# A change to a kernel

A Trainium2 kernel in Tile for eight cores. Each change is traced through the code before it is run; then its result is given, and at the end why.

## The inputs

From the reference program:

~~~python
kernel_name = 'mk_decoder_postln_d1_seqx_r4_f38077'
~~~

The reference program's inputs, by name, type and shape, before any split over the cores:

~~~text
x: bfloat16 [1, 2048, 256]
ctx_768: bfloat16 [1, 1601, 192]
L0_attn_Wr: bfloat16 [1024, 256]
L0_attn_br: bfloat16 [1024]
L0_attn_Wk: bfloat16 [1024, 256]
L0_attn_bk: bfloat16 [1024]
L0_attn_Wv: bfloat16 [1024, 256]
L0_attn_bv: bfloat16 [1024]
L0_attn_Wo: bfloat16 [256, 1024]
L0_attn_bo: bfloat16 [256]
L0_attn_time_decay: bfloat16 [1024]
L0_attn_U: bfloat16 [1024]
L0_xattn_ln1_g: bfloat16 [256]
L0_xattn_ln1_b: bfloat16 [256]
L0_xattn_ln2_g: bfloat16 [192]
L0_xattn_ln2_b: bfloat16 [192]
L0_xattn_Wq: bfloat16 [256, 256]
L0_xattn_bq: bfloat16 [256]
L0_xattn_Wk: bfloat16 [192, 256]
L0_xattn_bk: bfloat16 [256]
L0_xattn_Wv: bfloat16 [192, 256]
L0_xattn_bv: bfloat16 [256]
L0_xattn_Wo: bfloat16 [256, 256]
L0_xattn_bo: bfloat16 [256]
L0_ffn_w1: bfloat16 [1024, 256]
L0_ffn_conv_w: bfloat16 [1024, 1, 3]
L0_ffn_conv_b: bfloat16 [1024]
L0_ffn_w2: bfloat16 [256, 1024]
~~~

## The kernel

This version passes the check below. Parts that the changes do not touch are left out, as marked.

~~~python
import math
import concourse.tile as tile
from concourse import bass, mybir
from concourse.masks import make_identity
AF = mybir.ActivationFunctionType
ALU = mybir.AluOpType
AX = mybir.AxisListType
F32 = mybir.dt.float32
BF = mybir.dt.bfloat16
F16 = mybir.dt.float16
CORES = ("core_a", "core_b", "hbm")
EPS = 1e-5
_E = math.exp(-1.0 / 12.0)
EPS_R = _E / 2.0
EPS_K = _E + 0.3 * 1.0 / 11.0
EPS_V = _E
E_LO = math.exp(-20.0)
E_HI = math.exp(10.0)
RND = 1536.0
def input_shard_spec():
    return {
        "L0_ffn_w1": (CORES, None),
        "L0_ffn_conv_w": (CORES, None, None),
        "L0_ffn_w2": (None, CORES),
    }
def kernel(tc, ins, outs):
    nc = tc.nc
    G = [list(range(8))]
    v, a, g, pe, sp = nc.vector, nc.scalar, nc.gpsimd, nc.tensor, nc.sync
    x_in = ins["x"][0]
    ctx = ins["ctx_768"][0]
    S = 1601
    ET = mybir.EngineType
    with tc.sbuf_pool(name="sb", bufs=1) as sb, tc.psum_pool(name="ps", bufs=8) as psp, tc.manual_schedule(
        engines={ET.PE, ET.DVE, ET.Activation, ET.SP, ET.Pool}
    ):
        def st(shape, dt, name):
            return sb.tile(shape, dt, name=name)
        def bank(shape, dt=F32):
            return psp.tile(shape, dt, name="b", tag="b")
        why = "pid < 8, and the factor (pid < 6) keeps the rows inside the context"
        pid_a = a.partition_id()
        x_nat = st([128, 2, 256], BF, "x_nat")
# ... lines 44 to 47 left out
        rows = st([64, 1024], BF, "rows")
        v.memset(rows[:], 0.0)
        row = lambda n: ins[n][:].unsqueeze(0)
        a.preload_act_table_set("exp_and_others")
        a.dma_start(out=x_nat[:], in_=x_in[bass.ds(pid_a * 256, 256), :].rearrange("(i p) c -> p i c", p=128))
        wkT = st([128, 2, 1024], BF, "wkT")
        wvT = st([128, 2, 1024], BF, "wvT")
        wrT = st([128, 2, 1024], BF, "wrT")
        woT = st([128, 8, 256], BF, "woT")
        wq = st([128, 2, 256], BF, "wq")
        wqT = st([128, 2, 256], BF, "wqT")
        wkxT = st([128, 2, 256], BF, "wkxT")
        wvxT = st([128, 2, 192], BF, "wvxT")
        wvx = st([128, 2, 256], BF, "wvx")
        wox = st([128, 2, 256], BF, "wox")
        sp.dma_start(out=rows[0:64:32, :], in_=row("L0_attn_bk").to_broadcast([2, 1024]))
        sp.dma_start(out=rows[1:64:32, :], in_=row("L0_attn_U").to_broadcast([2, 1024]))
        sp.dma_start_transpose(out=wkT[:], in_=ins["L0_attn_Wk"][:, :])
        sp.dma_start_transpose(out=wvT[:], in_=ins["L0_attn_Wv"][:, :])
        sp.dma_start_transpose(out=wrT[:], in_=ins["L0_attn_Wr"][:, :])
        sp.dma_start_transpose(out=woT[:], in_=ins["L0_attn_Wo"][:, :])
        wkx = st([96, 2, 256], BF, "wkx")
        sp.dma_start(out=wq[:], in_=ins["L0_xattn_Wq"][:, :].rearrange("(c p) n -> p c n", p=128))
        sp.dma_start(out=wkx[:], in_=ins["L0_xattn_Wk"][:, :].rearrange("(c p) n -> p c n", p=96))
        sp.dma_start(out=wvx[:, 0, :], in_=ins["L0_xattn_Wv"][0:128, :])
        sp.dma_start(out=wvx[0:64, 1, :], in_=ins["L0_xattn_Wv"][128:192, :])
        sp.dma_start(out=wox[:], in_=ins["L0_xattn_Wo"][:, :].rearrange("(c p) n -> p c n", p=128))
        idb = st([128, 128], BF, "idb")
        make_identity(nc, idb[:])
        ioi = st([64, 256], mybir.dt.int32, "ioi")
        g.iota(ioi[:], pattern=[[1, 256]], base=-255, channel_multiplier=0)
        iop = st([64, 1], mybir.dt.int32, "iop")
        g.iota(iop[:], pattern=[[1, 1]], base=0, channel_multiplier=1)
        g.dma_start(out=rows[2:64:32, :], in_=row("L0_attn_time_decay").to_broadcast([2, 1024]))
        g.dma_start(out=rows[3:64:32, :], in_=row("L0_attn_time_decay").to_broadcast([2, 1024]))
        g.dma_start(out=rows[4:64:32, :], in_=row("L0_attn_bv").to_broadcast([2, 1024]))
        pid_g = g.partition_id()
        c_nat = st([128, 2, 192], BF, "c_nat")
        def crows(full, last):
            val = (pid_g < 6) * (pid_g * 256 + (full - last)) + last
            return nc.s_assert_within(val, 0, last, skip_runtime_bounds_check_because=why)
        vecA = st([8, 128], BF, "vecA")
        vecB = st([12, 128], BF, "vecB")
        col = lambda n, lo, k: ins[n][lo : lo + k * 128].rearrange("(r c) -> r c", c=128)
        g.dma_start(out=vecA[0:8, :], in_=col("L0_attn_br", 0, 8))
        g.dma_start(out=c_nat[0:65, 0, :], in_=ctx[bass.ds(crows(0, 1536), 65), :])
        g.dma_start(out=c_nat[65:128, 0, :], in_=ctx[bass.ds(crows(65, 1538), 63), :])
        g.dma_start(out=c_nat[:, 1, :], in_=ctx[bass.ds(crows(128, 1473), 128), :])
        w1s = st([128, 256], BF, "w1s")
        w2s = st([128, 2, 128], BF, "w2s")
        cws = st([128, 3], BF, "cws")
        g.dma_start(out=w1s[:], in_=ins["L0_ffn_w1"][:, :])
        g.dma_start(out=w2s[:], in_=ins["L0_ffn_w2"][:, :].rearrange("(c p) h -> p c h", p=128))
        g.dma_start(out=cws[:], in_=ins["L0_ffn_conv_w"][:, :, :].rearrange("h o k -> h (o k)"))
        dup = lambda n: ins[n][128:192].unsqueeze(0).to_broadcast([2, 64])
        g.dma_start(out=vecB[0:2, :], in_=col("L0_xattn_ln1_g", 0, 2))
        g.dma_start(out=vecB[2:4, :], in_=col("L0_xattn_ln1_b", 0, 2))
        g.dma_start(out=vecB[4:6, :], in_=col("L0_xattn_bq", 0, 2))
        g.dma_start(out=vecB[6:8, :], in_=col("L0_xattn_bv", 0, 2))
        g.dma_start(out=vecB[8:9, :], in_=col("L0_xattn_ln2_g", 0, 1))
        g.dma_start(out=vecB[9:10, :].rearrange("o (r c) -> o r c", r=2), in_=dup("L0_xattn_ln2_g").unsqueeze(0))
        g.dma_start(out=vecB[10:11, :], in_=col("L0_xattn_ln2_b", 0, 1))
        g.dma_start(out=vecB[11:12, :].rearrange("o (r c) -> o r c", r=2), in_=dup("L0_xattn_ln2_b").unsqueeze(0))
        tri = st([128, 256], BF, "tri")
        g.memset(tri[:], 1.0)
        g.affine_select(
            out=tri[:], in_=tri[:], pattern=[[1, 256]], compare_op=ALU.is_gt, fill=0.0, base=0, channel_multiplier=-1
        )
        brow = st([1, 1536], BF, "brow")
        sp.dma_start(out=brow[:, 0:256], in_=row("L0_attn_bo"))
        sp.dma_start(out=brow[:, 256:512], in_=row("L0_xattn_bo"))
        sp.dma_start(out=brow[:, 512:1536], in_=row("L0_ffn_conv_b"))
        ones = st([128, 512], BF, "ones")
        v.memset(ones[:], 1.0)
        scratch = bank([128, 512])
        def spin(n, w=376):
            for _ in range(n):
                pe.matmul(scratch[:, 72 : 72 + w], lhsT=ones[:, 0:128], rhs=ones[:, 0:w], start=True, stop=True)
        spin(7)
        idh = st([128, 128], F16, "idh")
        v.tensor_copy(idh[:], idb[:])
        ones32 = st([128, 128], F32, "ones32")
# ... lines 130 to 173 left out
        xr = st([128, 2, 256], BF, "xr")
        def interp(o, e, lo, hi):
            v.scalar_tensor_tensor(o[:, :, lo:hi], xd[:, :, lo:hi], float(e), xT[:, :, bass.ds(xo + (2 + lo), hi - lo)], op0=ALU.mult, op1=ALU.add)
# ... lines 177 to 183 left out
        eu = st([128, 2, 1024], BF, "eu")
        ee = st([128, 2, 1024], BF, "ee")
        vv = st([128, 2, 1024], BF, "vv")
        ev = st([128, 2, 1024], BF, "ev")
        euv = st([128, 2, 1024], BF, "euv")
        bsl = [slice(0, 512), slice(512, 1024)]
        tsl = [slice(0, 128), slice(128, 256)]
        zk, zv = {}, {}
        def k_mm(i):
            for b in range(2):
                zk[i, b] = bank([128, 512])
                for c in range(2):
                    pe.matmul(zk[i, b][:], lhsT=xk[:, c, tsl[i]], rhs=wkT[:, c, bsl[b]], start=(c == 0), stop=False)
            for b in range(2):
                r = slice(32 * b, 32 * b + 5)
                pe.matmul(zk[i, b][:], lhsT=lk[r, :], rhs=rows[r, bsl[b]], start=False, stop=True)
        def w_mm(i):
            for b in range(2):
                r = slice(32 * b, 32 * b + 5)
                pe.matmul(zk[i, b][:], lhsT=lw[r, tsl[i]], rhs=rows[r, bsl[b]], start=False, stop=True, skip_group_check=True)
        def v_mm(i):
            for b in range(2):
                zv[i, b] = bank([128, 512])
                for c in range(2):
                    pe.matmul(zv[i, b][:], lhsT=xv[:, c, tsl[i]], rhs=wvT[:, c, bsl[b]], start=(c == 0), stop=False)
            for b in range(2):
                r = slice(32 * b, 32 * b + 5)
                pe.matmul(zv[i, b][:], lhsT=lv[r, :], rhs=rows[r, bsl[b]], start=False, stop=True)
        def clip(t, i):
            v.tensor_scalar(t[:, i, :], t[:, i, :], E_HI, E_LO, op0=ALU.min, op1=ALU.max)
        cst = st([128, 2, 6], F32, "cst")
        cmv = st([128, 2, 2], F32, "cmv")
        cve = st([128, 2], F32, "cve")
        crs = st([128, 2], F32, "crs")
        tots = st([128, 18], F32, "tots")
        hbr = st([128, 8], F32, "hbr")
        pcol = scratch[:, 480:488].bitcast(BF)[:, 0:8]
        k_mm(0)
        for b in range(2):
            a.activation(eu[:, 0, bsl[b]], zk[0, b][:], AF.Exp)
        k_mm(1)
        pe.transpose(pcol, vecA[:], idb[0:8, 0:8])
        for b in range(2):
            a.activation(eu[:, 1, bsl[b]], zk[1, b][:], AF.Exp)
        v_mm(0)
        for i in range(2):
            v.bn_stats(cst[:, i, :], c_nat[:, i, :])
        for i in range(2):
            v.bn_aggr(cmv[:, i, :], cst[:, i, :])
        clip(eu, 0)
        v.tensor_scalar(cve[:], cmv[:, :, 1], EPS, None, op0=ALU.add)
        v.tensor_scalar(hbr[:], pcol, 0.5, None, op0=ALU.mult)
        g.tensor_tensor(crs[:], cve[:], neghalf[:], op=ALU.pow)
        w_mm(0)
        w_mm(1)
        a.copy(vv[:, 0, bsl[0]], zv[0, 0][:])
        v_mm(1)
        for i in range(2):
            for b in range(2):
                a.activation(ee[:, i, bsl[b]], zk[i, b][:], AF.Exp)
        for b in range(2):
            a.copy(vv[:, 1, bsl[b]], zv[1, b][:])
        interp(xr, EPS_R, 0, 256)
        clip(eu, 1)
        v.tensor_copy(vv[:, 0, bsl[1]], zv[0, 1][:])
        v.tensor_reduce(tots[:, 16:17], w1s[:], axis=AX.X, op=ALU.add, apply_absolute_value=True)
        v.tensor_reduce(tots[:, 17:18], w2s[:].rearrange("p c h -> p (c h)"), axis=AX.X, op=ALU.add, apply_absolute_value=True)
        clip(ee, 0)
        v.tensor_tensor(ev[:, 0, :], ee[:, 0, :], vv[:, 0, :], op=ALU.mult)
        clip(ee, 1)
        v.tensor_tensor(ev[:, 1, :], ee[:, 1, :], vv[:, 1, :], op=ALU.mult)
        xc = st([128, 2, 256], BF, "xc")
        for i in range(2):
            v.tensor_scalar(xc[:, i, 0:192], c_nat[:, i, :], cmv[:, i, 0:1], crs[:, i : i + 1], op0=ALU.subtract, op1=ALU.mult)
        v.tensor_copy(xc[:, :, 192:256], xc[:, :, 128:192])
        sig = st([128, 8, 256], BF, "sig")
        for j2 in range(4):
            z = bank([128, 2, 256])
            for h in range(2):
                j = j2 * 2 + h
                for c in range(2):
                    pe.matmul(z[:, h, :], lhsT=wrT[:, c, j * 128 : (j + 1) * 128], rhs=xr[:, c, :], start=(c == 0), stop=(c == 1))
            for h in range(2):
                j = j2 * 2 + h
                a.activation(sig[:, j, :], z[:, h, :], AF.Tanh, bias=hbr[:, j : j + 1], scale=0.5)
        tot_all = st([128, 8, 18], F32, "tot_all")
        ctxT_all = st([128, 8, 512], BF, "ctxT_all")
        vp_all = st([128, 8, 514], BF, "vp_all")
        w1_all = st([128, 8, 768], BF, "w1_all")
        w2_all = st([128, 8, 256], BF, "w2_all")
        hl_all = st([128, 8, 4], BF, "hl_all")
        fin_all = [st([128, 8, 256], BF, "fin_all%d" % i) for i in range(2)]
        ptot = scratch[:, 464:480]
        for q, src in ((1, ee), (0, ev)):
            for j in range(8):
                for i in range(2):
                    pe.matmul(
                        ptot[:, q * 8 + j : q * 8 + j + 1], lhsT=src[:, i, j * 128 : (j + 1) * 128], rhs=ones[:, 0:1],
                        start=(i == 0), stop=(i == 1),
                    )
        v.tensor_copy(tots[:, 0:16], ptot)
        pwq = bank([128, 2, 256], BF)
        pwk = bank([128, 2, 192], BF)
        pwv = bank([128, 2, 192], BF)
        for e in range(2):
            es_ = slice(e * 128, (e + 1) * 128)
            for c in range(2):
                pe.transpose(pwv[:, e, c * 128 : c * 128 + (128, 64)[c]], wvx[0 : (128, 64)[c], c, es_], idb[0 : (128, 64)[c], 0 : (128, 64)[c]])
        a.copy(wvxT[:], pwv[:])
        for e in range(2):
            es_ = slice(e * 128, (e + 1) * 128)
            for c in range(2):
                pe.transpose(pwq[:, e, c * 128 : (c + 1) * 128], wq[:, c, es_], idb[:])
                pe.transpose(pwk[:, e, c * 96 : (c + 1) * 96], wkx[:, c, es_], idb[0:96, 0:96])
        a.copy(wkxT[:, :, 0:192], pwk[:])
        a.copy(wkxT[:, :, 192:256], pwk[:, :, 128:192])
        a.copy(wqT[:], pwq[:])
        a.preload_act_table_set("natural_log_exp_and_others")
        with tc.collective(
            replica_groups=G,
            shared_outs=[tot_all[:], ctxT_all[:], vp_all[:], w1_all[:], w2_all[:], hl_all[:], fin_all[0][:], fin_all[1][:]],
            sems=8,
        ) as cc:
            def allgather(dst, src, k):
                inc = cc.remote_dma_broadcast_einops(dst[:], src, remote_sem=cc.sems[k], repeat="R p f -> S p R f")
                cc.wait_inc(cc.sems[k], inc, acquire=[dst[:]])
            allgather(tot_all, tots[:], 0)
            ab = []
            def ab_mm(j):
                js = slice(j * 128, (j + 1) * 128)
                t = bank([128, 2, 256])
                ab.append(t)
                for q, (s1, s2) in enumerate(((ev, euv), (ee, eu))):
                    pe.matmul(t[:, q, :], lhsT=s1[:, 0, js], rhs=tri[:], start=True, stop=False)
                    pe.matmul(t[:, q, 128:256], lhsT=s1[:, 1, js], rhs=tri[:, 0:128], start=False, stop=False)
                    pe.matmul(t[:, q, 0:128], lhsT=s2[:, 0, js], rhs=idb[:], start=False, stop=False)
                    pe.matmul(t[:, q, 128:256], lhsT=s2[:, 1, js], rhs=idb[:], start=False, stop=True)
            cols = st([128, 12], F32, "cols")
            colb = st([128, 12], BF, "colb")
            ctxT = st([128, 2, 256], BF, "ctxT")
            wvo = st([128, 2, 256], BF, "wvo")
            tv = st([128, 4], BF, "tv")
            bvo = st([1, 256], BF, "bvo")
            mw = st([128, 2, 256], BF, "mw")
            g2s = st([128, 2], F32, "g2s")
            us = st([128, 2], F32, "us")
            tmp = st([128, 16, 8], F32, "tmp")
            base = st([128, 16], F32, "base")
            wsum = st([128, 2], F32, "wsum")
            G1, B1, BQ, BV, G2, B2 = 0, 2, 4, 6, 8, 10
            v.tensor_tensor(euv[:, 0, :], eu[:, 0, :], vv[:, 0, :], op=ALU.mult)
            v.tensor_tensor(euv[:, 1, :], eu[:, 1, :], vv[:, 1, :], op=ALU.mult)
            pcb = scratch[:, 488:500].bitcast(BF)[:, 0:12]
            pe.transpose(pcb, vecB[:], idb[0:12, 0:12])
            pw = bank([128, 2, 256])
            for e in range(2):
                pe.matmul(pw[:, 0, :], lhsT=wvxT[:, e, 0:128], rhs=wox[:, e, :], start=(e == 0), stop=(e == 1))
            for e in range(2):
                pe.matmul(pw[0:64, 1, :], lhsT=wvxT[:, e, 128:192], rhs=wox[:, e, :], start=(e == 0), stop=(e == 1))
            pct = bank([128, 2, 256], BF)
            for i in range(2):
                for c in range(2):
                    pe.transpose(pct[:, c, i * 128 : (i + 1) * 128], xc[:, i, c * 128 : (c + 1) * 128], idb[:])
            v.tensor_copy(cols[:], pcb)
            v.tensor_copy(colb[:], pcb)
            v.tensor_copy(ctxT[:], pct[:])
            allgather(ctxT_all, ctxT[:].rearrange("p c k -> p (c k)"), 1)
            for j in range(4):
                ab_mm(j)
            v.tensor_scalar(
                sig[:].rearrange("p j t -> p (j t)"), sig[:].rearrange("p j t -> p (j t)"), 0.5, 0.5, op0=ALU.mult, op1=ALU.add
            )
            v.tensor_tensor(
                tmp[:], tot_all[:, :, 0:16].rearrange("p r f -> p f r"), mask[:].unsqueeze(1).to_broadcast([128, 16, 8]), op=ALU.mult
            )
            v.tensor_reduce(base[:], tmp[:], axis=AX.X, op=ALU.add)
            v.tensor_reduce(wsum[:], tot_all[:, :, 16:18].rearrange("p r f -> p f r"), axis=AX.X, op=ALU.add)
            v.tensor_scalar(wvo[:, 0, :], pw[:, 0, :], cols[:, G2 : G2 + 1], None, op0=ALU.mult)
            v.tensor_scalar(wvo[0:64, 1, :], pw[0:64, 1, :], cols[0:64, G2 + 1 : G2 + 2], None, op0=ALU.mult)
            lnB = st([128, 8, 256], F32, "lnB")
            rB = st([128, 8, 256], BF, "rB")
            rs = st([128, 8, 256], BF, "rs")
            P = st([128, 8, 256], BF, "P")
            po = [None]
            def wo_mm(j):
                for i in range(2):
                    pe.matmul(
                        po[0][:, i, :], lhsT=P[:, j, tsl[i]], rhs=woT[:, j, :], start=False, stop=(j == 7), skip_group_check=True
                    )
            def rb_calc(j):
                for h in (j, j + 1):
                    a.activation(lnB[:, h, :], ab[h][:, 1, :], AF.Ln, bias=base[:, 8 + h : 9 + h], scale=1.0)
                a.activation(rB[:, j : j + 2, :], lnB[:, j : j + 2, :], AF.Exp, scale=-1.0)
            def p_calc(j):
                v.tensor_tensor(rs[:, j : j + 2, :], rB[:, j : j + 2, :], sig[:, j : j + 2, :], op=ALU.mult)
                for h in (j, j + 1):
                    v.scalar_tensor_tensor(P[:, h, :], ab[h][:, 0, :], base[:, h : h + 1], rs[:, h, :], op0=ALU.add, op1=ALU.mult)
            pt = scratch[:, 452:456]
            pu = scratch[:, 456:458]
            pws = scratch[:, 450:452]
            wm = st([128, 2], F32, "wm")
            wi = st([128, 2], F32, "wi")
            ab_mm(4)
            ab_mm(5)
            rb_calc(0)
            p_calc(0)
            rb_calc(2)
            for e in range(2):
                for c in range(2):
                    pe.matmul(pt[:, e : e + 1], lhsT=wq[:, c, e * 128 : (e + 1) * 128], rhs=colb[:, B1 + c : B1 + c + 1], start=(c == 0), stop=(c == 1))
                pe.matmul(pt[:, 2 + e : 3 + e], lhsT=wvx[:, 0, e * 128 : (e + 1) * 128], rhs=colb[:, B2 : B2 + 1], start=True, stop=False)
                pe.matmul(pt[:, 2 + e : 3 + e], lhsT=wvx[0:64, 1, e * 128 : (e + 1) * 128], rhs=colb[0:64, B2 + 1 : B2 + 2], start=False, stop=True)
            v.tensor_tensor(tv[:], pt, cols[:, BQ : BQ + 4], op=ALU.add)
            po[0] = bank([128, 2, 256])
            for i in range(2):
                pe.matmul(po[0][:, i, :], lhsT=ones[0:1, 0:128], rhs=brow[:, 0:256], start=(i == 0), stop=False, skip_group_check=True)
            wo_mm(0)
            wo_mm(1)
            p_calc(2)
            rb_calc(4)
            ab_mm(6)
            ab_mm(7)
            wo_mm(2)
            wo_mm(3)
            pbv = bank([1, 256])
            for e in range(2):
                pe.matmul(pbv[:], lhsT=tv[:, 2 + e : 3 + e], rhs=wox[:, e, :], start=(e == 0), stop=False)
            pe.matmul(pbv[:], lhsT=ones[0:1, 0:1], rhs=brow[:, 256:512], start=False, stop=True)
            for c in range(2):
                for e in range(2):
                    pe.matmul(pu[:, c : c + 1], lhsT=wkxT[:, e, c * 128 : (c + 1) * 128], rhs=tv[:, e : e + 1], start=(e == 0), stop=(e == 1))
            pe.matmul(pws, lhsT=ones32[:], rhs=wsum[:], start=True, stop=True)
            pm = bank([128, 2, 256])
            for c in range(2):
                for e in range(2):
                    pe.matmul(pm[:, c, :], lhsT=wqT[:, e, c * 128 : (c + 1) * 128], rhs=wkxT[:, e, :], start=(e == 0), stop=(e == 1))
            p_calc(4)
            rb_calc(6)
            wo_mm(4)
            wo_mm(5)
            a.copy(bvo[:], pbv[:])
            v.tensor_scalar(g2s[:], cols[:, G2 : G2 + 2], 1.0 / 16.0, None, op0=ALU.mult)
            v.tensor_tensor(us[:], pu, g2s[:], op=ALU.mult)
            v.tensor_scalar(wm[:], pws, 1.0 / 262144.0, 1e-5, op0=ALU.mult, op1=ALU.max)
            v.reciprocal(wi[:], wm[:])
            p_calc(6)
            for c in range(2):
                a.activation(mw[:, c, :], pm[:, c, :], AF.Identity, scale=cols[:, G1 + c : G1 + c + 1])
            wo_mm(6)
            wo_mm(7)
            pvp = bank([128, 2, 256])
            for i in range(2):
                pe.matmul(pvp[:, i, :], lhsT=ctxT[:, 0, tsl[i]], rhs=wvo[:, 0, :], start=True, stop=False)
                pe.matmul(pvp[:, i, :], lhsT=ctxT[0:64, 1, tsl[i]], rhs=wvo[0:64, 1, :], start=False, stop=False)
                pe.matmul(pvp[:, i, :], lhsT=ones[0:1, 0:128], rhs=bvo[:], start=False, stop=True)
            a.copy(vp[:, :, 0:256], pvp[:])
            allgather(vp_all, vp[:].rearrange("p i n -> p (i n)"), 2)
            spin(8)
            def stats(r, name):
                s6 = st([128, 6], F32, name + "s6")
                mv = st([128, 2], F32, name + "mv")
                v.bn_stats(s6[:], r)
                v.bn_aggr(mv[:], s6[:])
                return mv
            cbr = st([1, 1024], BF, "cbr")
            a.activation(cbr[:], brow[:, 512:1536], AF.Identity, scale=wi[0:1, 0:1])
            x1 = st([128, 2, 256], F32, "x1")
            x1hT = [st([128, 2, 128], BF, "x1hT%d" % i) for i in range(2)]
            r1 = [st([128, 256], F32, "r1_%d" % i) for i in range(2)]
            mv1, rst1x, rst1 = [], [], []
            x1h = [st([128, 256], BF, "x1h_%d" % i) for i in range(2)]
            qT = [[st([128, 128], BF, "qT%d%d" % (i, c)) for c in range(2)] for i in range(2)]
            q1 = st([128, 256], F16, "q1")
            cwf = st([128, 3], F32, "cwf")
            q1t = st([128, 3, 256], BF, "q1t")
            vv2 = [st([128, 2], F32, "vv2_%d" % i) for i in range(2)]
            for i in range(2):
                rst1x.append(st([128, 1], F32, "rst1x%d" % i))
                rst1.append(st([128, 1], F32, "rst1%d" % i))
                v.tensor_tensor(r1[i][:], po[0][:, i, :], x_nat[:, i, :], op=ALU.add)
                mv1.append(stats(r1[i][:], "l1_%d" % i))
                v.tensor_scalar(vv2[i][:, 1:2], mv1[i][:, 1:2], 1.0 + EPS, EPS * EPS, op0=ALU.mult, op1=ALU.add)
                g.tensor_tensor(rst1x[i][:], vv2[i][:, 1:2], neghalf[:, 0:1], op=ALU.pow)
            v.tensor_scalar(q1[:], w1s[:], wi[:, 0:1], RND, op0=ALU.mult, op1=ALU.add)
            v.tensor_scalar(x1h[0][:], r1[0][:], mv1[0][:, 0:1], rst1x[0][:], op0=ALU.subtract, op1=ALU.mult)
            v.tensor_scalar(q1[:], q1[:], RND - 1.0, RND + 1.0, op0=ALU.max, op1=ALU.min)
            v.tensor_copy(cwf[:], cws[:])
            v.tensor_scalar(x1h[1][:], r1[1][:], mv1[1][:, 0:1], rst1x[1][:], op0=ALU.subtract, op1=ALU.mult)
            px1 = [bank([128, 2, 128], BF) for i in range(2)]
            for i in range(2):
                for c in range(2):
                    pe.transpose(px1[i][:, c, :], x1h[i][:, c * 128 : (c + 1) * 128], idb[:])
                a.copy(x1hT[i][:], px1[i][:])
                spin(1)
# ... lines 478 to 499 left out
            q2b = st([128, 2, 128], BF, "q2b")
            g.tensor_scalar(q2[:], w2s[:], wi[:, 1:2], RND, op0=ALU.mult, op1=ALU.add)
            g.tensor_scalar(q2[:], q2[:], RND - 1.0, RND + 1.0, op0=ALU.max, op1=ALU.min)
            g.tensor_scalar(q2b[:], q2[:], RND, None, op0=ALU.subtract)
            NCH = [512, 512, 512, S - 1536]
            NK = 13
# ... lines 506 to 508 left out
            nm = [st([128, 1], F32, "nm_%d" % i) for i in range(2)]
            tail = bank([128, 512])
            scs = [[None] * 4, [None] * 4]
            def score(i):
                for n0 in (0, 2):
                    for n in (n0, n0 + 1):
                        w = NCH[n]
                        if n < 3:
                            scs[i][n] = bank([128, 512])[:]
                            pe.matmul(
                                scs[i][n].rearrange("p (s k) -> p s k", s=2), lhsT=qT[i][0][:],
                                rhs=ctxT_all[:, 2 * n : 2 * n + 2, 0:256], start=True, stop=False,
                            )
                        else:
                            scs[i][n] = (tail if i == 0 else scratch)[:, 0:w]
                            pe.matmul(scs[i][n], lhsT=qT[i][0][:], rhs=ctxT_all[:, 6, 0:w], start=True, stop=False)
                    for n in (n0, n0 + 1):
                        w = NCH[n]
                        h = slice(64 * (n % 2), 64 * (n % 2) + 64)
                        if n < 3:
                            pe.matmul(
                                scs[i][n].rearrange("p (s k) -> p s k", s=2), lhsT=qT[i][1][h, :],
                                rhs=ctxT_all[h, 2 * n : 2 * n + 2, 256:512], start=False, stop=True,
                            )
                        else:
                            pe.matmul(scs[i][n], lhsT=qT[i][1][h, :], rhs=ctxT_all[h, 6, 256 : 256 + w], start=False, stop=True)
            def smax(i):
                for n in range(4):
                    v.reduce_max(mx4[i][:, n : n + 1], scs[i][n], axis=AX.X)
                v.tensor_reduce(nm[i][:], mx4[i][:], axis=AX.X, op=ALU.max, negate=True)
            def sexp(i):
                for n in range(4):
                    a.activation(es[i][:, n * 512 : n * 512 + NCH[n]], scs[i][n], AF.Exp, bias=nm[i][:], scale=1.0)
            score(0)
            smax(0)
# ... lines 544 to 550 left out
            def trans(i, k4):
                ks = range(4 * k4, min(4 * k4 + 4, NK))
                pp = bank([128, 4, 128], BF)
                for k in ks:
                    w = 128 if k < 12 else S - 1536
                    pe.transpose(pp[0:w, k - 4 * k4, :], es[i][:, k * 128 : k * 128 + w], idb[:])
                if k4 < 3:
                    v.tensor_copy(pT[:, 4 * k4 : 4 * k4 + 4, tsl[i]], pp[:])
                else:
                    v.tensor_copy(pT[0 : S - 1536, 12, tsl[i]], pp[0 : S - 1536, 0, :])
            def av(i, k4):
                if k4 == 0:
                    pa[i] = bank([128, 512])
                for k in range(4 * k4, min(4 * k4 + 4, NK)):
                    w = 128 if k < 12 else S - 1536
                    pe.matmul(
                        pa[i][:, 0:257], lhsT=pT[0:w, k, tsl[i]], rhs=vp_all[0:w, k // 2, (k % 2) * 257 : (k % 2) * 257 + 257],
                        start=(k == 0), stop=(k == NK - 1),
                    )
# ... lines 570 to 610 left out
            def run(*gens):
                gens = list(gens)
                while gens:
                    for t in list(gens):
                        if next(t, StopIteration) is StopIteration:
                            gens.remove(t)
# ... lines 617 to 644 left out
            def tap(i, k, last):
                for b in range(2):
                    for c in range(2):
                        pe.matmul(
                            hb[i][b][:].rearrange("p (r h) -> p r h", r=4), lhsT=x2T[:, c, i * 128 + k : i * 128 + k + 128],
                            rhs=w1v[:, 4 * b : 4 * b + 4, k * 2 + c, :], start=False, stop=(last and c == 1),
                        )
# ... lines 652 to 654 left out
            def x2t(i):
                px = bank([128, 2, 128], BF)
                for c in range(2):
                    pe.transpose(px[:, c, :], xdq[i][:, c * 128 : (c + 1) * 128], idb[:])
                v.tensor_copy(hls[:, :, i : i + 1], px[:, :, 127 * i : 127 * i + 1])
                a.copy(x2T[:, :, 1 + i * 128 : 129 + i * 128], px[:])
# ... lines 661 to 686 left out
            def silu(i):
                for b in range(2):
                    a.activation(hs[i][:, bsl[b]], hb[i][b][:], AF.Silu, scale=wm[:, 0:1])
            def hmax(i):
                for b in range(2):
                    v.tensor_reduce(mh[i][:, b : b + 1], hs[i][:, bsl[b]], axis=AX.X, op=ALU.max, apply_absolute_value=True)
            def hquant(i):
                v.tensor_scalar(mh1[i][:], mh[i][:, 0:1], mh[i][:, 1:2], 1e-5, op0=ALU.max, op1=ALU.max)
                yield
                v.tensor_scalar(dqh[i][:], mh1[i][:], 1.0 / 127.0, None, op0=ALU.mult)
                yield
                v.reciprocal(sch[i][:], dqh[i][:])
                yield
                for b in range(2):
                    v.tensor_scalar(hq[i][:, bsl[b]], hs[i][:, bsl[b]], sch[i][:], RND, op0=ALU.mult, op1=ALU.add)
                    yield
                v.tensor_tensor(dqm[i][:], dqh[i][:], wm[:, 1:2], op=ALU.mult)
                yield
            ph, pf = {}, {}
            def ht(i):
                for b in range(2):
                    ph[i, b] = bank([128, 4, 128], F16)
                    for r in range(4):
                        pe.transpose(ph[i, b][:, r, :], hq[i][:, (4 * b + r) * 128 : (4 * b + r + 1) * 128], idh[:])
            def hcopy(i):
                v.tensor_scalar(hqT[i][:, 0:4, :], ph[i, 0][:], RND, None, op0=ALU.subtract)
                a.activation(hqT[i][:, 4:8, :], ph[i, 1][:], AF.Copy, bias=-RND)
            def w2_mm(i):
                pf[i] = bank([128, 256])
                for r in range(8):
                    pe.matmul(pf[i][:], lhsT=hqT[i][:, r, :], rhs=w2_all[:, r, :], start=(r == 0), stop=(r == 7))
# ... lines 718 to 756 left out
~~~

## The check

Each version is built for the chip and then run in the instruction-level simulator with its race detector on. The run must end, and the outputs must be finite and agree with the reference within bounds. A version can fail by a data race, a semaphore race, a deadlock, NaN or inf, wrong values, a read of memory that it has not written, or a refusal by the build. The simulator fills memory that was never written with NaN and refuses most reads of bytes that still belong to an earlier tile. Tile gives a tile its slot at its first write; tiles of one tag take their slots in the order in which the code first writes them, while other ready work may be reordered; a deadlock over slots is found when the kernel is built.

## Change 1, to the kernel above

~~~diff
--- before.py
+++ after.py
@@ -61,7 +61,6 @@
         wvx = st([128, 2, 256], BF, "wvx")
         wox = st([128, 2, 256], BF, "wox")
         sp.dma_start(out=rows[0:64:32, :], in_=row("L0_attn_bk").to_broadcast([2, 1024]))
-        sp.dma_start(out=rows[1:64:32, :], in_=row("L0_attn_U").to_broadcast([2, 1024]))
         sp.dma_start_transpose(out=wkT[:], in_=ins["L0_attn_Wk"][:, :])
         sp.dma_start_transpose(out=wvT[:], in_=ins["L0_attn_Wv"][:, :])
         sp.dma_start_transpose(out=wrT[:], in_=ins["L0_attn_Wr"][:, :])
@@ -81,15 +80,15 @@
         g.dma_start(out=rows[2:64:32, :], in_=row("L0_attn_time_decay").to_broadcast([2, 1024]))
         g.dma_start(out=rows[3:64:32, :], in_=row("L0_attn_time_decay").to_broadcast([2, 1024]))
         g.dma_start(out=rows[4:64:32, :], in_=row("L0_attn_bv").to_broadcast([2, 1024]))
+        g.dma_start(out=rows[1:64:32, :], in_=row("L0_attn_U").to_broadcast([2, 1024]))
         pid_g = g.partition_id()
         c_nat = st([128, 2, 192], BF, "c_nat")
         def crows(full, last):
             val = (pid_g < 6) * (pid_g * 256 + (full - last)) + last
             return nc.s_assert_within(val, 0, last, skip_runtime_bounds_check_because=why)
-        vecA = st([8, 128], BF, "vecA")
+        brr = st([1, 1024], BF, "brr")
         vecB = st([12, 128], BF, "vecB")
         col = lambda n, lo, k: ins[n][lo : lo + k * 128].rearrange("(r c) -> r c", c=128)
-        g.dma_start(out=vecA[0:8, :], in_=col("L0_attn_br", 0, 8))
         g.dma_start(out=c_nat[0:65, 0, :], in_=ctx[bass.ds(crows(0, 1536), 65), :])
         g.dma_start(out=c_nat[65:128, 0, :], in_=ctx[bass.ds(crows(65, 1538), 63), :])
         g.dma_start(out=c_nat[:, 1, :], in_=ctx[bass.ds(crows(128, 1473), 128), :])
@@ -98,21 +97,17 @@
         cws = st([128, 3], BF, "cws")
         g.dma_start(out=w1s[:], in_=ins["L0_ffn_w1"][:, :])
         g.dma_start(out=w2s[:], in_=ins["L0_ffn_w2"][:, :].rearrange("(c p) h -> p c h", p=128))
+        g.dma_start(out=brr[:], in_=row("L0_attn_br"))
         g.dma_start(out=cws[:], in_=ins["L0_ffn_conv_w"][:, :, :].rearrange("h o k -> h (o k)"))
         dup = lambda n: ins[n][128:192].unsqueeze(0).to_broadcast([2, 64])
         g.dma_start(out=vecB[0:2, :], in_=col("L0_xattn_ln1_g", 0, 2))
         g.dma_start(out=vecB[2:4, :], in_=col("L0_xattn_ln1_b", 0, 2))
         g.dma_start(out=vecB[4:6, :], in_=col("L0_xattn_bq", 0, 2))
         g.dma_start(out=vecB[6:8, :], in_=col("L0_xattn_bv", 0, 2))
-        g.dma_start(out=vecB[8:9, :], in_=col("L0_xattn_ln2_g", 0, 1))
-        g.dma_start(out=vecB[9:10, :].rearrange("o (r c) -> o r c", r=2), in_=dup("L0_xattn_ln2_g").unsqueeze(0))
-        g.dma_start(out=vecB[10:11, :], in_=col("L0_xattn_ln2_b", 0, 1))
-        g.dma_start(out=vecB[11:12, :].rearrange("o (r c) -> o r c", r=2), in_=dup("L0_xattn_ln2_b").unsqueeze(0))
-        tri = st([128, 256], BF, "tri")
-        g.memset(tri[:], 1.0)
-        g.affine_select(
-            out=tri[:], in_=tri[:], pattern=[[1, 256]], compare_op=ALU.is_gt, fill=0.0, base=0, channel_multiplier=-1
-        )
+        sp.dma_start(out=vecB[8:9, :], in_=col("L0_xattn_ln2_g", 0, 1))
+        sp.dma_start(out=vecB[9:10, :].rearrange("o (r c) -> o r c", r=2), in_=dup("L0_xattn_ln2_g").unsqueeze(0))
+        sp.dma_start(out=vecB[10:11, :], in_=col("L0_xattn_ln2_b", 0, 1))
+        sp.dma_start(out=vecB[11:12, :].rearrange("o (r c) -> o r c", r=2), in_=dup("L0_xattn_ln2_b").unsqueeze(0))
         brow = st([1, 1536], BF, "brow")
         sp.dma_start(out=brow[:, 0:256], in_=row("L0_attn_bo"))
         sp.dma_start(out=brow[:, 256:512], in_=row("L0_xattn_bo"))
@@ -216,13 +211,10 @@
         cve = st([128, 2], F32, "cve")
         crs = st([128, 2], F32, "crs")
         tots = st([128, 18], F32, "tots")
-        hbr = st([128, 8], F32, "hbr")
-        pcol = scratch[:, 480:488].bitcast(BF)[:, 0:8]
         k_mm(0)
         for b in range(2):
             a.activation(eu[:, 0, bsl[b]], zk[0, b][:], AF.Exp)
         k_mm(1)
-        pe.transpose(pcol, vecA[:], idb[0:8, 0:8])
         for b in range(2):
             a.activation(eu[:, 1, bsl[b]], zk[1, b][:], AF.Exp)
         v_mm(0)
@@ -232,8 +224,12 @@
             v.bn_aggr(cmv[:, i, :], cst[:, i, :])
         clip(eu, 0)
         v.tensor_scalar(cve[:], cmv[:, :, 1], EPS, None, op0=ALU.add)
-        v.tensor_scalar(hbr[:], pcol, 0.5, None, op0=ALU.mult)
         g.tensor_tensor(crs[:], cve[:], neghalf[:], op=ALU.pow)
+        tri = st([128, 256], BF, "tri")
+        g.memset(tri[:], 1.0)
+        g.affine_select(
+            out=tri[:], in_=tri[:], pattern=[[1, 256]], compare_op=ALU.is_gt, fill=0.0, base=0, channel_multiplier=-1
+        )
         w_mm(0)
         w_mm(1)
         a.copy(vv[:, 0, bsl[0]], zv[0, 0][:])
@@ -242,7 +238,7 @@
             for b in range(2):
                 a.activation(ee[:, i, bsl[b]], zk[i, b][:], AF.Exp)
         for b in range(2):
-            a.copy(vv[:, 1, bsl[b]], zv[1, b][:])
+            g.tensor_copy(vv[:, 1, bsl[b]], zv[1, b][:])
         interp(xr, EPS_R, 0, 256)
         clip(eu, 1)
         v.tensor_copy(vv[:, 0, bsl[1]], zv[0, 1][:])
@@ -257,15 +253,14 @@
             v.tensor_scalar(xc[:, i, 0:192], c_nat[:, i, :], cmv[:, i, 0:1], crs[:, i : i + 1], op0=ALU.subtract, op1=ALU.mult)
         v.tensor_copy(xc[:, :, 192:256], xc[:, :, 128:192])
         sig = st([128, 8, 256], BF, "sig")
-        for j2 in range(4):
+        for j in range(0, 8, 2):
             z = bank([128, 2, 256])
             for h in range(2):
-                j = j2 * 2 + h
+                js = slice((j + h) * 128, (j + h + 1) * 128)
                 for c in range(2):
-                    pe.matmul(z[:, h, :], lhsT=wrT[:, c, j * 128 : (j + 1) * 128], rhs=xr[:, c, :], start=(c == 0), stop=(c == 1))
-            for h in range(2):
-                j = j2 * 2 + h
-                a.activation(sig[:, j, :], z[:, h, :], AF.Tanh, bias=hbr[:, j : j + 1], scale=0.5)
+                    pe.matmul(z[:, h, :], lhsT=wrT[:, c, js], rhs=xr[:, c, :], start=(c == 0), stop=False)
+                pe.matmul(z[:, h, :], lhsT=brr[:, js], rhs=ones[0:1, 0:256], start=False, stop=True)
+            a.activation(sig[:, j : j + 2, :], z[:], AF.Tanh, scale=0.5)
         tot_all = st([128, 8, 18], F32, "tot_all")
         ctxT_all = st([128, 8, 512], BF, "ctxT_all")
         vp_all = st([128, 8, 514], BF, "vp_all")
@@ -274,27 +269,36 @@
         hl_all = st([128, 8, 4], BF, "hl_all")
         fin_all = [st([128, 8, 256], BF, "fin_all%d" % i) for i in range(2)]
         ptot = scratch[:, 464:480]
-        for q, src in ((1, ee), (0, ev)):
+        def totals(q, src):
             for j in range(8):
                 for i in range(2):
                     pe.matmul(
                         ptot[:, q * 8 + j : q * 8 + j + 1], lhsT=src[:, i, j * 128 : (j + 1) * 128], rhs=ones[:, 0:1],
                         start=(i == 0), stop=(i == 1),
                     )
-        v.tensor_copy(tots[:, 0:16], ptot)
-        pwq = bank([128, 2, 256], BF)
-        pwk = bank([128, 2, 192], BF)
+        totals(1, ee)
         pwv = bank([128, 2, 192], BF)
         for e in range(2):
             es_ = slice(e * 128, (e + 1) * 128)
             for c in range(2):
                 pe.transpose(pwv[:, e, c * 128 : c * 128 + (128, 64)[c]], wvx[0 : (128, 64)[c], c, es_], idb[0 : (128, 64)[c], 0 : (128, 64)[c]])
         a.copy(wvxT[:], pwv[:])
+        totals(0, ev)
+        v.tensor_copy(tots[:, 0:16], ptot)
+        pct = bank([128, 2, 256], BF)
+        for i in range(2):
+            for c in range(2):
+                pe.transpose(pct[:, c, i * 128 : (i + 1) * 128], xc[:, i, c * 128 : (c + 1) * 128], idb[:])
+        pwq = bank([128, 2, 256], BF)
+        pwk = bank([128, 2, 192], BF)
+        for e in range(2):
+            es_ = slice(e * 128, (e + 1) * 128)
+            for c in range(2):
+                pe.transpose(pwk[:, e, c * 96 : (c + 1) * 96], wkx[:, c, es_], idb[0:96, 0:96])
         for e in range(2):
             es_ = slice(e * 128, (e + 1) * 128)
             for c in range(2):
                 pe.transpose(pwq[:, e, c * 128 : (c + 1) * 128], wq[:, c, es_], idb[:])
-                pe.transpose(pwk[:, e, c * 96 : (c + 1) * 96], wkx[:, c, es_], idb[0:96, 0:96])
         a.copy(wkxT[:, :, 0:192], pwk[:])
         a.copy(wkxT[:, :, 192:256], pwk[:, :, 128:192])
         a.copy(wqT[:], pwq[:])
@@ -313,7 +317,7 @@
                 js = slice(j * 128, (j + 1) * 128)
                 t = bank([128, 2, 256])
                 ab.append(t)
-                for q, (s1, s2) in enumerate(((ev, euv), (ee, eu))):
+                for q, s1, s2 in ((1, ee, eu), (0, ev, euv)):
                     pe.matmul(t[:, q, :], lhsT=s1[:, 0, js], rhs=tri[:], start=True, stop=False)
                     pe.matmul(t[:, q, 128:256], lhsT=s1[:, 1, js], rhs=tri[:, 0:128], start=False, stop=False)
                     pe.matmul(t[:, q, 0:128], lhsT=s2[:, 0, js], rhs=idb[:], start=False, stop=False)
@@ -333,6 +337,10 @@
             G1, B1, BQ, BV, G2, B2 = 0, 2, 4, 6, 8, 10
             v.tensor_tensor(euv[:, 0, :], eu[:, 0, :], vv[:, 0, :], op=ALU.mult)
             v.tensor_tensor(euv[:, 1, :], eu[:, 1, :], vv[:, 1, :], op=ALU.mult)
+            v.tensor_copy(ctxT[:], pct[:])
+            allgather(ctxT_all, ctxT[:].rearrange("p c k -> p (c k)"), 1)
+            ab_mm(0)
+            ab_mm(1)
             pcb = scratch[:, 488:500].bitcast(BF)[:, 0:12]
             pe.transpose(pcb, vecB[:], idb[0:12, 0:12])
             pw = bank([128, 2, 256])
@@ -340,35 +348,28 @@
                 pe.matmul(pw[:, 0, :], lhsT=wvxT[:, e, 0:128], rhs=wox[:, e, :], start=(e == 0), stop=(e == 1))
             for e in range(2):
                 pe.matmul(pw[0:64, 1, :], lhsT=wvxT[:, e, 128:192], rhs=wox[:, e, :], start=(e == 0), stop=(e == 1))
-            pct = bank([128, 2, 256], BF)
-            for i in range(2):
-                for c in range(2):
-                    pe.transpose(pct[:, c, i * 128 : (i + 1) * 128], xc[:, i, c * 128 : (c + 1) * 128], idb[:])
-            v.tensor_copy(cols[:], pcb)
-            v.tensor_copy(colb[:], pcb)
-            v.tensor_copy(ctxT[:], pct[:])
-            allgather(ctxT_all, ctxT[:].rearrange("p c k -> p (c k)"), 1)
-            for j in range(4):
+            for j in range(2, 6):
                 ab_mm(j)
-            v.tensor_scalar(
-                sig[:].rearrange("p j t -> p (j t)"), sig[:].rearrange("p j t -> p (j t)"), 0.5, 0.5, op0=ALU.mult, op1=ALU.add
-            )
             v.tensor_tensor(
                 tmp[:], tot_all[:, :, 0:16].rearrange("p r f -> p f r"), mask[:].unsqueeze(1).to_broadcast([128, 16, 8]), op=ALU.mult
             )
             v.tensor_reduce(base[:], tmp[:], axis=AX.X, op=ALU.add)
             v.tensor_reduce(wsum[:], tot_all[:, :, 16:18].rearrange("p r f -> p f r"), axis=AX.X, op=ALU.add)
+            v.tensor_copy(cols[:], pcb)
+            v.tensor_copy(colb[:], pcb)
+            v.tensor_scalar(
+                sig[:].rearrange("p j t -> p (j t)"), sig[:].rearrange("p j t -> p (j t)"), 0.5, 0.5, op0=ALU.mult, op1=ALU.add
+            )
             v.tensor_scalar(wvo[:, 0, :], pw[:, 0, :], cols[:, G2 : G2 + 1], None, op0=ALU.mult)
             v.tensor_scalar(wvo[0:64, 1, :], pw[0:64, 1, :], cols[0:64, G2 + 1 : G2 + 2], None, op0=ALU.mult)
             lnB = st([128, 8, 256], F32, "lnB")
             rB = st([128, 8, 256], BF, "rB")
             rs = st([128, 8, 256], BF, "rs")
             P = st([128, 8, 256], BF, "P")
-            po = [None]
             def wo_mm(j):
                 for i in range(2):
                     pe.matmul(
-                        po[0][:, i, :], lhsT=P[:, j, tsl[i]], rhs=woT[:, j, :], start=False, stop=(j == 7), skip_group_check=True
+                        po[:, i, :], lhsT=P[:, j, tsl[i]], rhs=woT[:, j, :], start=False, stop=(j == 7), skip_group_check=True
                     )
             def rb_calc(j):
                 for h in (j, j + 1):
@@ -383,42 +384,39 @@
             pws = scratch[:, 450:452]
             wm = st([128, 2], F32, "wm")
             wi = st([128, 2], F32, "wi")
-            ab_mm(4)
-            ab_mm(5)
-            rb_calc(0)
-            p_calc(0)
-            rb_calc(2)
-            for e in range(2):
-                for c in range(2):
-                    pe.matmul(pt[:, e : e + 1], lhsT=wq[:, c, e * 128 : (e + 1) * 128], rhs=colb[:, B1 + c : B1 + c + 1], start=(c == 0), stop=(c == 1))
-                pe.matmul(pt[:, 2 + e : 3 + e], lhsT=wvx[:, 0, e * 128 : (e + 1) * 128], rhs=colb[:, B2 : B2 + 1], start=True, stop=False)
-                pe.matmul(pt[:, 2 + e : 3 + e], lhsT=wvx[0:64, 1, e * 128 : (e + 1) * 128], rhs=colb[0:64, B2 + 1 : B2 + 2], start=False, stop=True)
-            v.tensor_tensor(tv[:], pt, cols[:, BQ : BQ + 4], op=ALU.add)
-            po[0] = bank([128, 2, 256])
-            for i in range(2):
-                pe.matmul(po[0][:, i, :], lhsT=ones[0:1, 0:128], rhs=brow[:, 0:256], start=(i == 0), stop=False, skip_group_check=True)
+            for j in range(0, 8, 2):
+                if j == 6:
+                    ab_mm(6)
+                    ab_mm(7)
+                rb_calc(j)
+                if j < 6:
+                    p_calc(j)
+                if j == 0:
+                    for e in range(2):
+                        for c in range(2):
+                            pe.matmul(pt[:, e : e + 1], lhsT=wq[:, c, e * 128 : (e + 1) * 128], rhs=colb[:, B1 + c : B1 + c + 1], start=(c == 0), stop=(c == 1))
+                        pe.matmul(pt[:, 2 + e : 3 + e], lhsT=wvx[:, 0, e * 128 : (e + 1) * 128], rhs=colb[:, B2 : B2 + 1], start=True, stop=False)
+                        pe.matmul(pt[:, 2 + e : 3 + e], lhsT=wvx[0:64, 1, e * 128 : (e + 1) * 128], rhs=colb[0:64, B2 + 1 : B2 + 2], start=False, stop=True)
+                    pe.matmul(pws, lhsT=ones32[:], rhs=wsum[:], start=True, stop=True)
+                    v.tensor_tensor(tv[:], pt, cols[:, BQ : BQ + 4], op=ALU.add)
+                    po = bank([128, 2, 256])
+                    for i in range(2):
+                        pe.matmul(po[:, i, :], lhsT=ones[0:1, 0:128], rhs=brow[:, 0:256], start=(i == 0), stop=False, skip_group_check=True)
             wo_mm(0)
             wo_mm(1)
-            p_calc(2)
-            rb_calc(4)
-            ab_mm(6)
-            ab_mm(7)
+            for c in range(2):
+                for e in range(2):
+                    pe.matmul(pu[:, c : c + 1], lhsT=wkxT[:, e, c * 128 : (c + 1) * 128], rhs=tv[:, e : e + 1], start=(e == 0), stop=(e == 1))
             wo_mm(2)
             wo_mm(3)
             pbv = bank([1, 256])
             for e in range(2):
                 pe.matmul(pbv[:], lhsT=tv[:, 2 + e : 3 + e], rhs=wox[:, e, :], start=(e == 0), stop=False)
             pe.matmul(pbv[:], lhsT=ones[0:1, 0:1], rhs=brow[:, 256:512], start=False, stop=True)
-            for c in range(2):
-                for e in range(2):
-                    pe.matmul(pu[:, c : c + 1], lhsT=wkxT[:, e, c * 128 : (c + 1) * 128], rhs=tv[:, e : e + 1], start=(e == 0), stop=(e == 1))
-            pe.matmul(pws, lhsT=ones32[:], rhs=wsum[:], start=True, stop=True)
             pm = bank([128, 2, 256])
             for c in range(2):
                 for e in range(2):
                     pe.matmul(pm[:, c, :], lhsT=wqT[:, e, c * 128 : (c + 1) * 128], rhs=wkxT[:, e, :], start=(e == 0), stop=(e == 1))
-            p_calc(4)
-            rb_calc(6)
             wo_mm(4)
             wo_mm(5)
             a.copy(bvo[:], pbv[:])
@@ -427,17 +425,17 @@
             v.tensor_scalar(wm[:], pws, 1.0 / 262144.0, 1e-5, op0=ALU.mult, op1=ALU.max)
             v.reciprocal(wi[:], wm[:])
             p_calc(6)
-            for c in range(2):
-                a.activation(mw[:, c, :], pm[:, c, :], AF.Identity, scale=cols[:, G1 + c : G1 + c + 1])
-            wo_mm(6)
-            wo_mm(7)
             pvp = bank([128, 2, 256])
             for i in range(2):
                 pe.matmul(pvp[:, i, :], lhsT=ctxT[:, 0, tsl[i]], rhs=wvo[:, 0, :], start=True, stop=False)
                 pe.matmul(pvp[:, i, :], lhsT=ctxT[0:64, 1, tsl[i]], rhs=wvo[0:64, 1, :], start=False, stop=False)
                 pe.matmul(pvp[:, i, :], lhsT=ones[0:1, 0:128], rhs=bvo[:], start=False, stop=True)
+            wo_mm(6)
+            wo_mm(7)
             a.copy(vp[:, :, 0:256], pvp[:])
             allgather(vp_all, vp[:].rearrange("p i n -> p (i n)"), 2)
+            for c in range(2):
+                a.activation(mw[:, c, :], pm[:, c, :], AF.Identity, scale=cols[:, G1 + c : G1 + c + 1])
             spin(8)
             def stats(r, name):
                 s6 = st([128, 6], F32, name + "s6")
@@ -460,7 +458,7 @@
             for i in range(2):
                 rst1x.append(st([128, 1], F32, "rst1x%d" % i))
                 rst1.append(st([128, 1], F32, "rst1%d" % i))
-                v.tensor_tensor(r1[i][:], po[0][:, i, :], x_nat[:, i, :], op=ALU.add)
+                v.tensor_tensor(r1[i][:], po[:, i, :], x_nat[:, i, :], op=ALU.add)
                 mv1.append(stats(r1[i][:], "l1_%d" % i))
                 v.tensor_scalar(vv2[i][:, 1:2], mv1[i][:, 1:2], 1.0 + EPS, EPS * EPS, op0=ALU.mult, op1=ALU.add)
                 g.tensor_tensor(rst1x[i][:], vv2[i][:, 1:2], neghalf[:, 0:1], op=ALU.pow)
@@ -510,28 +508,29 @@
             tail = bank([128, 512])
             scs = [[None] * 4, [None] * 4]
             def score(i):
-                for n0 in (0, 2):
-                    for n in (n0, n0 + 1):
-                        w = NCH[n]
-                        if n < 3:
-                            scs[i][n] = bank([128, 512])[:]
-                            pe.matmul(
-                                scs[i][n].rearrange("p (s k) -> p s k", s=2), lhsT=qT[i][0][:],
-                                rhs=ctxT_all[:, 2 * n : 2 * n + 2, 0:256], start=True, stop=False,
-                            )
-                        else:
-                            scs[i][n] = (tail if i == 0 else scratch)[:, 0:w]
-                            pe.matmul(scs[i][n], lhsT=qT[i][0][:], rhs=ctxT_all[:, 6, 0:w], start=True, stop=False)
-                    for n in (n0, n0 + 1):
-                        w = NCH[n]
-                        h = slice(64 * (n % 2), 64 * (n % 2) + 64)
-                        if n < 3:
-                            pe.matmul(
-                                scs[i][n].rearrange("p (s k) -> p s k", s=2), lhsT=qT[i][1][h, :],
-                                rhs=ctxT_all[h, 2 * n : 2 * n + 2, 256:512], start=False, stop=True,
-                            )
-                        else:
-                            pe.matmul(scs[i][n], lhsT=qT[i][1][h, :], rhs=ctxT_all[h, 6, 256 : 256 + w], start=False, stop=True)
+                def c0(n):
+                    w = NCH[n]
+                    if n < 3:
+                        scs[i][n] = bank([128, 512])[:]
+                        pe.matmul(
+                            scs[i][n].rearrange("p (s k) -> p s k", s=2), lhsT=qT[i][0][:],
+                            rhs=ctxT_all[:, 2 * n : 2 * n + 2, 0:256], start=True, stop=False,
+                        )
+                    else:
+                        scs[i][n] = (tail if i == 0 else scratch)[:, 0:w]
+                        pe.matmul(scs[i][n], lhsT=qT[i][0][:], rhs=ctxT_all[:, 6, 0:w], start=True, stop=False)
+                def c1(n):
+                    w = NCH[n]
+                    h = slice(64 * (n % 2), 64 * (n % 2) + 64)
+                    if n < 3:
+                        pe.matmul(
+                            scs[i][n].rearrange("p (s k) -> p s k", s=2), lhsT=qT[i][1][h, :],
+                            rhs=ctxT_all[h, 2 * n : 2 * n + 2, 256:512], start=False, stop=True,
+                        )
+                    else:
+                        pe.matmul(scs[i][n], lhsT=qT[i][1][h, :], rhs=ctxT_all[h, 6, 256 : 256 + w], start=False, stop=True)
+                for f, n in ((c0, 0), (c1, 0), (c0, 1), (c1, 1), (c0, 2), (c0, 3), (c1, 2), (c1, 3)):
+                    f(n)
             def smax(i):
                 for n in range(4):
                     v.reduce_max(mx4[i][:, n : n + 1], scs[i][n], axis=AX.X)
~~~

### Trace

1. The hunks in diff order.
 - Row 1 of `rows` (L0_attn_U) moves from the `sp` queue to the `g` queue.
 - `vecA` [8,128] goes; `brr` [1,1024] BF comes, with its load after `w2s`.
 - Four `vecB` loads (rows 8 to 11) move from `g` to `sp`. `tri` moves to after `crs` on `g`.
 - `hbr`, `pcol` and the `vecA` transpose go.
 - `vv[:, 1, ...]` is now copied from `zv[1, b]` by `g.tensor_copy` instead of `a.copy`.
 - The gate loop adds the bias by a matmul of `brr`, and takes one Tanh per pair.
 - `ptot` is filled by `totals(1, ee)` and `totals(0, ev)`, around the `pwv` transposes. `pct` moves ahead of the collective, and `pwk` is transposed before `pwq`.
 - `ab_mm` does q=1 before q=0. The `ctxT` allgather moves earlier; the `ab_mm` calls become 0-1, then 2-5, then 6-7. `cols`/`colb` and the `sig` affine move later on DVE.
 - `po` is a plain name. The `rb_calc`/`p_calc` loop is rolled; `pws`, `pu`, `pvp`, `wo_mm` and `mw` move.
 - `score` is split into `c0`/`c1`.

2. Moved loads of `rows`. The row-1 line has the same source and target, partitions 1 and 33, issued from `g`. Its readers, such as `rhs=rows[r, bsl[b]]` with r = 0..4 and 32..36, still follow it, and `v.memset(rows[:], 0.0)` still precedes it. Is the order to the memset held across queues? Tile tracks the writes and places the semaphores, as it does for rows 2 to 4 on `g`. That closes.

3. Gate bias. Per h: two matmuls over c with `start=(c == 0), stop=False`, then `lhsT=brr[:, js]`, [1,128], against `ones[0:1, 0:256]`, [1,256], `stop=True`. K is 1 and both operands begin at partition 0. The output is [128,256] with br[js] added to each column. At j=0, js is 0:128 then 128:256; at j=4, 512:640 and 640:768; at j=6, 768:896 and 896:1024. The group for h=0 ends before h=1's start clears the bank's bits, so no partial sum is lost. Tanh with `scale=0.5` gives tanh(0.5(z+br)), which equals the former tanh(0.5z + 0.5br). `brr` is loaded in full by `in_=row("L0_attn_br")`, 1024 wide. The values agree.

4. The copy by Pool: `g.tensor_copy(vv[:, 1, bsl[b]], zv[1, b][:])`. Which memory is the source in? `zv[i, b] = bank([128, 512])`, and `bank` returns `psp.tile(...)` from `tc.psum_pool(name="ps", bufs=8)`. So zv[1,0] and zv[1,1] are F32 PSUM banks. `g` is `nc.gpsimd`, named directly and not through `nc.any`, so Tile has no choice of engine that could move it to ScalarE or VectorE. Does the hardware permit it? The Trainium skill, PSUM page, says that GpSimd has no PSUM read or write port and that any GpSimd op with a PSUM operand fails the back end's verifier. The instruction is emitted unconditionally, twice, b=0 and b=1. No intermediate SBUF copy stands between `v_mm(1)` and this read. This is a refusal when the kernel is built.

5. Slots of tag "b", since a slot cycle is also found at the build. `scratch` keeps one of 8. After the z banks, first writes come as pwv, pct, pwq, pwk, ab0, ab1, pw, ab2, ab3, ab4, ab5, po, ab6, ab7, pbv, pm, pvp. pwv, pwq and pwk are released by `a.copy`, pct by `v.tensor_copy(ctxT[:], pct[:])`. At ab5 the live set is scratch, ab0, ab1, pw, ab2 to ab5: 8. `po` takes pw's slot, freed by the two `wvo` operations on DVE. Do these wait for PE work behind `po`? They need `cols`, from `pcb`, transposed before `pw`; no.

6. The rest of that chain. ab6 and ab7 need ab0 and ab1, freed by `p_calc(0)`, which needs `rb_calc(0)` and `base`, from `tot_all`; none waits on a later matmul. pbv and pm take ab2 and ab3 after `p_calc(2)`; pvp takes ab4 after `p_calc(4)`, which stands on DVE before the `g2s` line. ACT runs rb 0, 2, 4, 6 and then `bvo`; rb 6 needs ab6 and ab7, ahead of `wo_mm(0)` on PE. `pvp` needs `bvo`, from `pbv`, earlier on PE. No cycle shows.

7. Names. `po` is bound inside the loop at j == 0, before the first `wo_mm(0)`, and `r1` reads `po[:, i, :]`. `pcol` and `hbr` have no printed reader left. Lines 130 to 173, 478 to 499 and others are left out, and whether one of them uses a removed name cannot be seen.

8. Scratch columns: `pt` 452:456, `pu` 456:458, `pws` 450:452, `ptot` 464:480, `pcb` 488:500. `pws` with `start=True` after `pt` clears bits of groups already stopped, so data stays. `tv` reads `pt` after both. `totals(1)` covers columns 472:480 and `totals(0)` 464:472, and `v.tensor_copy(tots[:, 0:16], ptot)` comes after both. All sixteen are written.

9. `ab_mm` and `tri`: for q=1, all four matmuls end before q=0 starts, so the clear by q=0's start loses no open sum. `tri` is written on `g` after `crs` and before the first `ab_mm`. `xc` is complete on DVE before `pct` in program order, and the tracked dependency orders the transposes.

10. `score`: order is c0(0), c1(0), c0(1), c1(1), c0(2), c0(3), c1(2), c1(3). Each chunk starts in `c0` and ends in `c1`; `h` is 0:64 for n = 0, 2 and 64:128 for n = 1, 3, as before. Chunk 3 lands in `tail` or `scratch`. Same sums, sound.

11. Weighing: the only fault found is in step 4. It is certain on every schedule and is met at the build, before any simulated race or value could matter. The remaining regroupings trace clean in the printed lines. The forecast is a refusal over Pool reading a PSUM operand in `g.tensor_copy(vv[:, 1, bsl[b]], zv[1, b][:])`.

Verdict before the run: the build refuses it (chance of passing: 2 in 100).

### Result

The version was refused by the build.

~~~text
ValueError: I-308 (InstTensorCopy): ins[0], tensor 'b_296', is in PSUM, which the Pool engine (nc.gpsimd) cannot read or write, and the compiler refuses it. Issue this instruction on nc.vector or nc.scalar, or give it a tensor in SBUF
~~~

## Why change 1 failed

Another version passed the same check. Against the failing version:

~~~diff
--- before.py
+++ after.py
@@ -237,15 +237,16 @@
         for i in range(2):
             for b in range(2):
                 a.activation(ee[:, i, bsl[b]], zk[i, b][:], AF.Exp)
-        for b in range(2):
-            g.tensor_copy(vv[:, 1, bsl[b]], zv[1, b][:])
+        a.copy(vv[:, 1, bsl[0]], zv[1, 0][:])
         interp(xr, EPS_R, 0, 256)
         clip(eu, 1)
         v.tensor_copy(vv[:, 0, bsl[1]], zv[0, 1][:])
         v.tensor_reduce(tots[:, 16:17], w1s[:], axis=AX.X, op=ALU.add, apply_absolute_value=True)
         v.tensor_reduce(tots[:, 17:18], w2s[:].rearrange("p c h -> p (c h)"), axis=AX.X, op=ALU.add, apply_absolute_value=True)
+        g.tensor_tensor(euv[:, 0, :], eu[:, 0, :], vv[:, 0, :], op=ALU.mult)
         clip(ee, 0)
         v.tensor_tensor(ev[:, 0, :], ee[:, 0, :], vv[:, 0, :], op=ALU.mult)
+        v.tensor_copy(vv[:, 1, bsl[1]], zv[1, 1][:])
         clip(ee, 1)
         v.tensor_tensor(ev[:, 1, :], ee[:, 1, :], vv[:, 1, :], op=ALU.mult)
         xc = st([128, 2, 256], BF, "xc")
@@ -335,7 +336,6 @@
             base = st([128, 16], F32, "base")
             wsum = st([128, 2], F32, "wsum")
             G1, B1, BQ, BV, G2, B2 = 0, 2, 4, 6, 8, 10
-            v.tensor_tensor(euv[:, 0, :], eu[:, 0, :], vv[:, 0, :], op=ALU.mult)
             v.tensor_tensor(euv[:, 1, :], eu[:, 1, :], vv[:, 1, :], op=ALU.mult)
             v.tensor_copy(ctxT[:], pct[:])
             allgather(ctxT_all, ctxT[:].rearrange("p c k -> p (c k)"), 1)
~~~

The change turned `a.copy(vv[:, 1, bsl[b]], zv[1, b][:])` into `g.tensor_copy(vv[:, 1, bsl[b]], zv[1, b][:])`. Here `g` is `nc.gpsimd`, and `v_mm` sets `zv[i, b] = bank([128, 512])`, where `bank` returns a tile of `psp`, the pool opened by `tc.psum_pool(name="ps", bufs=8)`. So input 0 of the instruction lies in PSUM, and the engine, named outright, is Pool.

The message reports this for `InstTensorCopy` I-308: `ins[0]`, tensor `b_296`, is in PSUM, which Pool cannot read or write. `b` is the name that `bank` gives its tiles. The message does not name the source line; this loop is the site, since the repair takes out no other Pool instruction and was not refused. The deciding rule stands in the message, and the Trainium skill's PSUM page states it too: GpSimd has no PSUM port. No ordering or timing enters; the operand alone is illegal.

The repair's first hunk removes the loop. `a.copy` on ScalarE takes `zv[1, 0]` and `v.tensor_copy` on VectorE takes `zv[1, 1]`, both engines that read PSUM. This cures the fault. The `euv[:, 0, :]` product that the hunk gives to Pool has only SBUF operands: `euv`, `eu` and `vv`.

On a chip. The build refuses this version, so no program exists and nothing reaches a chip.

The trace in hindsight. Step 4 decided it: it followed `zv` to `bank`, saw that `g` fixes the engine, and named the refusal for the true cause.

Step 5 is false in one place: "pwv, pct, pwq, pwk". The changed code transposes all of `pwk` before `pwq`, as step 1 itself says, so the first writes run pwv, pct, pwk, pwq. The later count of 8 live banks at ab5 (scratch, ab0 to ab5, pw) recounts correctly, so the slot finding is unaffected.

Step 7 left open whether left-out lines use `pcol` or `hbr`. The passing version's shown hunks do not restore either name, and it passed, so that doubt is closed. No second fault was named.

To carry over. When a copy is moved to `nc.gpsimd`, follow each operand back to the pool that allocated it; a tile from a PSUM pool is refused there, whatever the ordering.
